# A change to a kernel

A Trainium2 kernel in raw Bass. Each change is traced through the code before it is run; then its result is given, and at the end why.

## The inputs

From the reference program:

~~~python
kernel_name = 'mk_metaformer_d2_conv_nchw1024_r4_d5f992'
~~~

The reference program's inputs, by name, type and shape:

~~~text
x: float32 [4, 256, 24, 24]
L0_conv_global_token: float32 [1, 1, 64]
L0_conv_in_proj_w: float32 [256, 64]
L0_conv_conv_w: float32 [128, 4]
L0_conv_conv_b: float32 [128]
L0_conv_x_proj_w: float32 [36, 128]
L0_conv_dt_proj_w: float32 [128, 4]
L0_conv_dt_proj_b: float32 [128]
L0_conv_A_log: float32 [128, 16]
L0_conv_D: float32 [128]
L0_conv_out_proj_w: float32 [64, 128]
L0_ffn_gate_w: float32 [8, 256]
L0_ffn_w1: float32 [8, 1024, 256]
L0_ffn_w2: float32 [8, 256, 1024]
L1_conv_global_token: float32 [1, 1, 64]
L1_conv_in_proj_w: float32 [256, 64]
L1_conv_conv_w: float32 [128, 4]
L1_conv_conv_b: float32 [128]
L1_conv_x_proj_w: float32 [36, 128]
L1_conv_dt_proj_w: float32 [128, 4]
L1_conv_dt_proj_b: float32 [128]
L1_conv_A_log: float32 [128, 16]
L1_conv_D: float32 [128]
L1_conv_out_proj_w: float32 [64, 128]
L1_ffn_gate_w: float32 [8, 256]
L1_ffn_w13_weight: float32 [8, 1024, 256]
L1_ffn_w2_weight: float32 [8, 256, 512]
~~~

## The kernel

This version passes the check below. Parts that the changes do not touch are left out, as marked.

~~~python
from contextlib import ExitStack, contextmanager
import concourse.bass as bass
from concourse import mybir
F32 = mybir.dt.float32
BF16 = mybir.dt.bfloat16
U32 = mybir.dt.uint32
ALU = mybir.AluOpType
ACT = mybir.ActivationFunctionType
AX = mybir.AxisListType.X
P = 128
BATCH, SIDE = 4, 24
PIX = SIDE * SIDE
TOK = BATCH * PIX
ROWS = 4
PT = ROWS * SIDE
T = 4 * PT
NT = TOK // PT
TPB = PIX // PT
N = 16
TAPS = 4
E = 8
# ... lines 22 to 27 left out
CN = 4
# ... lines 29 to 31 left out
BC = 96
# ... lines 33 to 38 left out
PACKW = _at
@contextmanager
def semaphores(nc):
    made = []
    def new(name):
        made.append(nc.alloc_semaphore(name))
        return made[-1]
    yield new
    nc.clear_and_free_semaphores(made)
    nc.all_engine_barrier()
def wait(eng, sem, count):
    if isinstance(count, int) and count <= 0:
        return
    eng.wait_ge(sem, count)
# ... lines 53 to 57 left out
def layer_norm(nc, m, L, eps, tok=None, loads=()):
    X, ps, ones = m["X"], m["ps"], m["ones_c"]
    seq = tok is not None
    NB = 2 * BATCH if seq else 6
    W = TOK // NB
# ... lines 63 to 68 left out
    def rows(v):
# ... lines 70 to 72 left out
    with ExitStack() as ctx:
        new = ctx.enter_context(semaphores(nc))
        sem = {k: new(f"{L}_{k}") for k in ("mean", "cent", "sq", "var", "ln", "rstd", "norm")}
        sq = ctx.enter_context(nc.sbuf_tensor(f"{L}_sq", [P, 2, 2, W], F32))
        rs = ctx.enter_context(nc.sbuf_tensor(f"{L}_rs", [P, 2, 2, W], F32))
        block = ctx.enter_context(nc.Block())
        @block.sync
        def _(sp):
            for dst, src, s in loads:
                sp.dma_start(dst, src).then_inc(s, 16)
        @block.tensor
        def _(pe):
            for q in range(NB + 1):
                if q < NB:
                    wait(pe, sem["cent"], q - 1)
                    for i in range(2):
                        mm = nc.tensor.matmul(ps[:, q % 2, 0:W], ones[:], X[:, i, q * W:(q + 1) * W],
                                              start=(i == 0), stop=(i == 1))
                    mm.then_inc(sem["mean"], 1)
                if q > 0:
                    b = q - 1
                    pe.wait_ge(sem["sq"], 2 * b + 2)
                    wait(pe, sem["ln"], b - 1)
                    for i in range(2):
                        mm = nc.tensor.matmul(ps[:, 2 + b % 2, 0:W], ones[:], sq[:, b % 2, i, :],
                                              start=(i == 0), stop=(i == 1))
                    mm.then_inc(sem["var"], 1)
        @block.vector
        def _(dve):
            if seq:
                dve.wait_ge(loads[0][2], 16)
                for b in range(BATCH):
                    nc.vector.memset(m["Xn"][:, b * IMG:b * IMG + 1], 0.0)
                    nc.vector.tensor_copy(m["Xn"][:, b * IMG + 1:b * IMG + PAD], tok)
            for q in range(NB + 1):
                if q < NB:
                    dve.wait_ge(sem["mean"], q + 1)
                    nc.vector.tensor_tensor(block_of(q), X[:, :, q * W:(q + 1) * W].rearrange(
                        "p i (h w) -> p i h w", w=IN), both(ps[:, q % 2, 0:W]), ALU.subtract
                        ).then_inc(sem["cent"], 1)
                if q > 0:
                    b = q - 1
                    dve.wait_ge(sem["rstd"], b + 1)
                    nc.vector.tensor_tensor(block_of(b), block_of(b), both(rs[:, b % 2, 0, :]), ALU.mult
                                            ).then_inc(sem["norm"], 1)
        @block.scalar
        def _(act):
            nc.scalar.preload_act_table_set(EXP_LN)
            for q in range(NB + 1):
                if q < NB:
                    act.wait_ge(sem["cent"], q + 1)
                    wait(act, sem["var"], q - 1)
                    for i in range(2):
                        nc.scalar.activation(rows(sq[:, q % 2, i, :]), block_of(q)[:, i], ACT.Square
                                             ).then_inc(sem["sq"], 1)
                if q > 0:
                    b = q - 1
                    act.wait_ge(sem["var"], b + 1)
                    wait(act, sem["norm"], b - 1)
                    nc.scalar.activation(rs[:, b % 2, 1, :], ps[:, 2 + b % 2, 0:W], ACT.Ln, bias=eps
                                         ).then_inc(sem["ln"], 1)
                    act.wait_ge(sem["ln"], b + 1)
                    nc.scalar.activation(rs[:, b % 2, 0, :], rs[:, b % 2, 1, :], ACT.Exp, scale=-0.5
                                         ).then_inc(sem["rstd"], 1)
def softplus_steps(nc, act, pool, sem, s, ps, bias, u, dt, w, k):
    def absolute():
        nc.scalar.activation(s["a"], ps, ACT.Abs, bias=bias).then_inc(sem["abs"], 1)
    def relu():
        nc.scalar.activation(s["r"], ps, ACT.Relu, bias=bias).then_inc(sem["relu"], 1)
# ... lines 142 to 152 left out
    def lost():
        pool.wait_ge(sem["g"], k + 1)
        nc.gpsimd.tensor_tensor(s["a"], s["e"], s["g"], ALU.subtract).then_inc(sem["sum"], 1)
    def add_log():
        pool.wait_ge(sem["l"], k + 1)
        pool.wait_ge(sem["sum"], 3 * k + 1)
        nc.gpsimd.tensor_tensor(s["e"], s["a"], s["l"], ALU.add).then_inc(sem["sum"], 1)
    def add_relu():
        pool.wait_ge(sem["relu"], k + 1)
        pool.wait_ge(sem["sum"], 3 * k + 2)
        nc.gpsimd.tensor_tensor(dt, s["e"], s["r"], ALU.add).then_inc(sem["sum"], 1)
    def times_u():
        pool.wait_ge(sem["sum"], 3 * k + 3)
        nc.gpsimd.tensor_tensor(w, dt, u, ALU.mult).then_inc(sem["w"], 1)
    return (absolute, relu, decayed, plus_one, minus_one, log), (lost, add_log, add_relu, times_u)
def mamba(nc, m, L, wp):
    X, Xn, ps, ident = m["X"], m["Xn"], m["ps"], m["ident"]
    def par(name, rows=P):
# ... lines 171 to 174 left out
    FOLDS = ((0, 1, 0), (1, 1, 1), (2, 0, 0), (3, 0, 1), (4, 0, 2))
    with ExitStack() as ctx:
        new = ctx.enter_context(semaphores(nc))
        def sb(name, shape, dt=F32):
            return ctx.enter_context(nc.sbuf_tensor(f"{L}_{name}", shape, dt))
        sem = {k: new(f"{L}_{k}") for k in
               "u_in z_in u zs xp abs relu e f g l sum w hi r1 mid parts b dbu da scan carry hc y yz out res".split()}
        tsem = {k: new(f"{L}_tok_{k}") for k in ("abs", "relu", "e", "f", "g", "l", "sum", "w")}
# ... lines 183 to 194 left out
        sp = {k: sb("sp_" + k, [P, T]) for k in "arefgl"}
# ... lines 196 to 218 left out
        block = ctx.enter_context(nc.Block())
        @block.tensor
        def _(pe):
            def u_in(t, img, which):
                if 0 in which:
                    wait(pe, sem["relu"], t)
                for k in which:
                    g, j, back = FOLDS[k]
                    mm = nc.tensor.matmul(ua_ps[:, j * (T // 2):(j + 1) * (T // 2)], fold[:, g, :],
                                          column(t, img, back), start=(k in (0, 2)), stop=(k in (1, 4)))
                if 4 in which:
                    mm.then_inc(sem["u_in"], 1)
            def z_in(t, img):
# ... lines 232 to 234 left out
                for j in range(2):
                    mm = nc.tensor.matmul(zb_ps[:, j * (T // 2):(j + 1) * (T // 2)], w_z[:, j, :],
                                          column(t, img, 0), start=True, stop=True)
                mm.then_inc(sem["z_in"], 1)
            def project_bc(t, r):
                pe.wait_ge(sem["u"], t + 1)
                wait(pe, sem["zs"], max(t, 1) if isinstance(t, int) else t)
                nc.tensor.matmul(zb_ps[0:BC, :], par("bc"), u[:, r, :], start=True, stop=True).then_inc(sem["xp"], 1)
# ... lines 243 to 259 left out
            def project_out(t):
                pe.wait_ge(sem["yz"], t + 1)
                for j in range(2):
                    mm = nc.tensor.matmul(zb_ps[:, 0:T // 2], w_out[:, j, :], js(yz[:])[:, j, :],
                                          start=(j == 0), stop=(j == 1))
                mm.then_inc(sem["out"], 1)
# ... lines 266 to 315 left out
        def _(act):
            def steps(t, r):
                return softplus_steps(nc, act, None, sem, {k: v[:] for k, v in sp.items()}, ua_ps, par("dt_b"),
# ... lines 319 to 329 left out
            def b_high(t):
                act.wait_ge(sem["xp"], 2 * t + 1)
                wait(act, sem["r1"], t)
                nc.scalar.copy(hi[0:BC, :], zb_ps[0:BC, :]).then_inc(sem["hi"], 1)
            def b_mid(t):
                act.wait_ge(sem["r1"], t + 1)
                wait(act, sem["parts"], t)
                nc.scalar.copy(mid[0:BC, :], r1[0:BC, :]).then_inc(sem["mid"], 1)
# ... lines 338 to 342 left out
            def decay(t, r, n):
                g = t * N + n
                if n == 0:
                    act.wait_ge(sem["sum"], 3 * t + 3)
# ... lines 347 to 354 left out
            nc.scalar.copy(w_dt[:], bank(0, P)).then_inc(s_tok, 1)
# ... lines 356 to 366 left out
            of_tok = softplus_steps(nc, act, None, tsem, {k: tok[:, 2 + q:3 + q] for q, k in enumerate("arefgl")},
# ... lines 368 to 377 left out
            def tile(t, r, more):
                for n in range(N):
                    decay(t, r, n)
                    if not more:
                        continue
                    if n == A0:
                        b_high(t + 1)
                    if n == A0 + 1:
                        dt_head(t + 1, 1 - r)
                        steps(t + 1, r)[2]()
                    if n == A0 + 2:
                        b_mid(t + 1)
                        steps(t + 1, r)[3]()
                    if n == A0 + 3:
                        steps(t + 1, r)[4]()
                    if n == A1:
                        nc.scalar.preload_act_table_set(LN)
                        steps(t + 1, r)[5]()
                        nc.scalar.preload_act_table_set(SILU)
                        if more == 2:
                            silu_u(t + 2, r)
                        silu_z(t + 1, 1 - r)
                        nc.scalar.preload_act_table_set(EXP_LN)
# ... lines 401 to 406 left out
        def _(dve):
# ... lines 408 to 420 left out
            def times_b(t, r, n):
# ... lines 422 to 426 left out
                nc.vector.tensor_tensor(dbu[:, n % NDBU, :], w[:, r, :], b_ps(n), ALU.mult).then_inc(sem["dbu"], 1)
# ... lines 428 to 436 left out
            def gate(t, r):
# ... lines 438 to 440 left out
                nc.vector.tensor_tensor(yz[:], zs[:, r, :], y_ps[r], ALU.mult).then_inc(sem["yz"], 1)
# ... lines 442 to 448 left out
            nc.vector.tensor_scalar(diagD[:], ident[:], par("D"), None, ALU.mult).then_inc(s_fold, 1)
            dve.wait_ge(s_tok, 4)
            nc.vector.tensor_scalar(ubc[:], m["ones"][:], tok[:, 0:1], None, ALU.mult).then_inc(s_tok, 1)
# ... lines 452 to 456 left out
            nc.vector.tensor_scalar(carry[:, 0, :], bank(5, N), tok[:, 9:10], None, ALU.mult).then_inc(s_tok, 1)
            dve.wait_ge(s_tok, 8)
            def tile(t, r, p, slot, last):
                for n in range(N):
                    if n + 1 < N:
                        times_b(t, r, n + 1)
                    elif not last:
                        times_b(t + 1, 1 - r, 0)
                    scan(t, n, slot)
                    if n == D_GATE and not (isinstance(t, int) and t == 0):
                        gate(t - 1, 1 - r)
                    if n == D_SPLIT and not last:
                        split_one(t + 1, 1 - r, p + 1)
                    if n == D_SPLIT + 2 and not last:
                        split_two(t + 1, 1 - r)
                    if n == D_RES and not (isinstance(t, int) and t == 0):
                        residual(t - 1)
# ... lines 474 to 485 left out
        def _(pool):
            def steps(t, r):
                return softplus_steps(nc, None, pool, sem, {k: v[:] for k, v in sp.items()}, None, None,
# ... lines 489 to 499 left out
            for step in softplus_steps(nc, None, pool, tsem, {k: tok[:, 2 + q:3 + q] for q, k in enumerate("arefgl")},
                                       None, None, tok[:, 0:1], tok[:, 8:9], tok[:, 9:10], 0)[1]:
                step()
            def tile(t, r, p, last):
                for n in range(N):
                    times_c(t, r, p, n)
                    if not last:
                        if n == P0:
                            steps(t + 1, 1 - r)[0]()
                        if n == P1:
                            steps(t + 1, 1 - r)[1]()
                        if n == P1 + 1:
                            wait(pool, sem["da"], t * N)
                            steps(t + 1, 1 - r)[2]()
                        if n == P1 + 2:
                            wait(pool, sem["dbu"], t * N)
                            steps(t + 1, 1 - r)[3]()
# ... lines 517 to 521 left out
        def _(sp_):
            def count(v):
                return v if isinstance(v, int) else sp_.to_reg(v)
            def spread_c(t, r, p):
                spread, stored, split = count(16 * p), count(16 * (p + 1)), count(t + 1)
                used = [count((t - 2) * N + (k + 1) * CN) for k in range(N // CN)]
                sp_.wait_ge(sem["r1"], split)
                for k in range(N // CN):
                    wait(sp_, s_cld[r][k], spread)
                sp_.dma_start(c_rows[r], r1[N:2 * N, :]).then_inc(s_cst[r], 16)
                sp_.wait_ge(s_cst[r], stored)
                for k in range(N // CN):
                    wait(sp_, sem["hc"], used[k])
                    src = c_rows[r, k * CN:(k + 1) * CN, :].rearrange("n t -> (n t)").unsqueeze(0).to_broadcast([P, CN * T])
                    sp_.dma_start(crep[:, r, k * CN:(k + 1) * CN, :].rearrange("p n t -> p (n t)"), src
                                  ).then_inc(s_cld[r][k], 16)
            def pair(p):
                spread_c(2 * p, 0, p)
                spread_c(2 * p + 1, 1, p)
            tile_pairs(sp_, pair)
TS = 128
KT = (2 * TOK + E * (TS - 1)) // TS
NQ = TOK // P
D = 256
KD = (KT + 1) // 2
class Chain:
    def __init__(self, eng, sem):
        self.eng, self.sem, self.n = eng, sem, 0
    def __call__(self, ins):
        self.n += 1
        ins.then_inc(self.sem, 1)
        self.eng.wait_ge(self.sem, self.n)
def route(nc, m, L, gate, grouped):
    ps, iota = m["ps"], m["iota"]
    Xn = m["Xn"][:, 0:2 * TOK].rearrange("p (q i t) -> p q i t", i=2, t=P)
    rows = m["Xn"][:, 0:2 * TOK].rearrange("p (q d) -> p q d", d=D)
    with ExitStack() as ctx:
        new = ctx.enter_context(semaphores(nc))
# ... lines 560 to 567 stand in the diff
        one = sb("one", [P, 4, NQ])
        cnt = sb("cnt", [P, 4, E])
# ... lines 570 to 575 stand in the diff
            return v.unsqueeze(2).to_broadcast([P, NQ, E])
        def per_expert(v):
            return v.unsqueeze(1).to_broadcast([P, NQ, E])
        flat = "p q e -> p (q e)"
        @block.tensor
        def _(pe):
            for q in range(NQ):
                for i in range(2):
                    mm = nc.tensor.matmul(ps[:, 0, q * E:(q + 1) * E], Xn[:, q, i, :],
                                          gate[:, i * E:(i + 1) * E], start=(i == 0), stop=(i == 1))
            mm.then_inc(sem["logit"], 1)
            for q in range(NQ):
                b = 1 + q % 4
                wait(pe, sem["rows_d"] if q % 2 else sem["rows_a"], (q - 4) // 2 + 1 if q >= 4 else 0)
                for i in range(2):
                    mm = nc.tensor.transpose(ps[:, b, i * P:(i + 1) * P], Xn[:, q, i, :], m["ident"][:])
                mm.then_inc(sem["turned"], 1)
            pe.wait_ge(sem["marks"], 1)
# ... lines 594 to 599 stand in the diff
                act.wait_ge(sem["turned"], q + 1)
                nc.scalar.copy(rows[:, q, :], ps[:, 1 + q % 4, 0:D]).then_inc(sem["rows_a"], 1)
            act.wait_ge(sem["ask_e"], 1)
            if grouped:
                nc.scalar.activation(sc[:], sc[:], ACT.Exp).then_inc(sem["expo"], 1)
            else:
                nc.scalar.activation(one[:, 1, :], one[:, 0, :], ACT.Exp).then_inc(sem["expo"], 1)
        @block.vector
        def _(dve):
            link = Chain(dve, sem["chain"])
            for q in range(1, NQ, 2):
                dve.wait_ge(sem["turned"], q + 1)
                nc.vector.tensor_copy(rows[:, q, :], ps[:, 1 + q % 4, 0:D]).then_inc(sem["rows_d"], 1)
            dve.wait_ge(sem["logit"], 1)
            link(nc.vector.tensor_copy(lg[:].rearrange(flat), ps[:, 0, 0:NQ * E]))
            def top(values):
                for q in range(NQ):
                    ins = nc.vector.max(mx[:, q, :], values[:, q, :])
# ... lines 618 to 622 left out
            if not grouped:
                top(lg)
                nc.vector.tensor_tensor(one[:, 0, :], mx[:, :, 1], mx[:, :, 0], ALU.subtract).then_inc(sem["ask_e"], 1)
                dve.wait_ge(sem["expo"], 1)
# ... lines 627 to 629 left out
            else:
                link(nc.vector.tensor_reduce(one[:, 0, :], lg[:], AX, ALU.max))
                nc.vector.tensor_tensor(sc[:], lg[:], per_token(one[:, 0, :]), ALU.subtract).then_inc(sem["ask_e"], 1)
                dve.wait_ge(sem["expo"], 1)
# ... lines 634 to 662 left out
            nc.vector.tensor_tensor(mp[:], tmp[:], ma[:], ALU.subtract).then_inc(sem["marks"], 1)
            dve.wait_ge(sem["rank"], 1)
            K = TOK // TS
            link(nc.vector.tensor_copy(cnt[:, 0, :], ps[:, 6, 0:E]))
            link(nc.vector.tensor_scalar(steps[:, 0:K], iota[:, 0:K], float(TS), None, ALU.mult))
            link(nc.vector.tensor_tensor(big[:, 0:E * K].rearrange("p (e k) -> p e k", e=E),
                                         cnt[:, 0, :].unsqueeze(2).to_broadcast([P, E, K]),
                                         steps[:, 0:K].unsqueeze(1).to_broadcast([P, E, K]), ALU.is_gt))
            link(nc.vector.tensor_reduce(cnt[:, 1, :], big[:, 0:E * K].rearrange("p (e k) -> p e k", e=E), AX, ALU.add))
            link(nc.vector.tensor_tensor_scan(cnt[:, 2, :], m["ones"][:, 0:E], cnt[:, 1, :], 0.0, ALU.mult, ALU.add))
            link(nc.vector.tensor_tensor(cnt[:, 3, :], cnt[:, 2, :], cnt[:, 1, :], ALU.subtract))
            link(nc.vector.tensor_scalar(cnt[:, 3, :], cnt[:, 3, :], float(TS), None, ALU.mult))
            link(nc.vector.tensor_tensor(big[:].rearrange("p (k e) -> p k e", e=E),
                                         cnt[:, 2, :].unsqueeze(1).to_broadcast([P, 2 * KD, E]),
                                         iota[:, 0:2 * KD].unsqueeze(2).to_broadcast([P, 2 * KD, E]), ALU.is_le))
            link(nc.vector.tensor_reduce(tef[:], big[:].rearrange("p (k e) -> p k e", e=E), AX, ALU.add))
            link(nc.vector.tensor_scalar(tef[:], tef[:], float(E - 1), None, ALU.min))
            link(nc.vector.tensor_copy(m["tile_e"][:], tef[:]))
            link(nc.vector.tensor_tensor(sc[:], ps[:, 5, 0:NQ * E].rearrange("p (q e) -> p q e", e=E),
                                         per_expert(cnt[:, 3, :]), ALU.add))
# ... lines 683 to 702 stand in the diff
    HB = FB // 2 if gated else FB
    BF = 4
    NBH = FB // BF
    NBK = 2 * NBH
    AB = 1 if gated else NBH
    with ExitStack() as ctx:
        new = ctx.enter_context(semaphores(nc))
        def sb(name, shape, dt=F32):
            return ctx.enter_context(nc.sbuf_tensor(f"{L}_{name}", shape, dt))
        def sems(name, n=2):
# ... lines 713 to 727 stand in the diff
        def loop(eng, body):
            body(0, 0)
            body(1, 1)
            with eng.Fori(1, (KD - 1) // 2) as p:
                body(2 * p, 0)
                body(2 * p + 1, 1)
            for k in range(2 * ((KD - 1) // 2), KD):
# ... lines 735 to 753 stand in the diff
            for k in range(2 * ((KD - 3) // 2), KD):
                if k + 2 < KD:
# ... lines 756 to 768 stand in the diff
                mm.then_inc(sem["turned"], 1)
            def body(k, r):
                e = [pe.value_load(m["tile_e"][0:1, bass.ds(2 * k + h, 1)], min_val=0, max_val=E - 1)
                     for h in range(tiles(k))]
                pe.wait_ge(sem["xt"], k + 1)
                for h in range(tiles(k)):
                    pe.wait_ge(sem["staged"], 2 * k + h + 1)
                    for b in range(NBH):
                        if gated:
                            wait(pe, sem["up" if b else "act"], (k - 1) * 2 + h + 1)
                        else:
                            wait(pe, sem["act"], (k - 1) * NBK + h * NBH + b + 1)
                        for f in range(BF * b, BF * (b + 1)):
                            for i in range(2):
                                mm = nc.tensor.matmul(
                                    ps[:, h * NBH + b, (f % BF) * TS:(f % BF + 1) * TS],
                                    w1_t[:, h, i, f * P:(f + 1) * P],
                                    xT[:, r, i, h, :], start=(i == 0), stop=(i == 1))
                        mm.then_inc(sem["hid"], 1)
                if not (isinstance(k, int) and k == KD - 1):
                    turn(k + 1, 1 - r)
                wait(pe, sem["yev"], k)
                for h in range(tiles(k)):
                    if gated:
                        pe.wait_ge(sem["up"], 2 * k + h + 1)
                    else:
                        pe.wait_ge(sem["act"], k * NBK + (h + 1) * NBH)
                    for f in range(HB):
                        mm = nc.tensor.matmul(ps[:, 7, h * D:(h + 1) * D], hT[:, r, h, f, :],
                                              w2[:, bass.ds(e[h], 1), f, :].rearrange("p e d -> p (e d)"),
                                              start=(f == 0), stop=(f == HB - 1))
                mm.then_inc(sem["out"], 1)
# ... lines 801 to 805 left out
        def _(act):
            def body(k, r):
                wait(act, sem["out"], k - 1)
                for h in range(tiles(k)):
                    for b in range(AB):
                        act.wait_ge(sem["hid"], k * NBK + h * NBH + b + 1)
                        dst = (gl if gated else hT)[:, r, h, BF * b:BF * (b + 1), :].rearrange("p b t -> p (b t)")
                        nc.scalar.activation(dst, ps[:, h * NBH + b, :], ACT.Silu if gated else ACT.Gelu
                                             ).then_inc(sem["act"], 1)
            loop(act, body)
        @block.vector
        def _(dve):
            def move_x(k, r):
                dve.wait_ge(sem["turned"], k + 1)
                wait(dve, sem["hid"], (k - 1) * NBK)
                nc.vector.tensor_copy(xT[:, r].rearrange("p i h t -> p (i h t)"), ps[:, 6, :]
                                      ).then_inc(sem["xt"], 1)
            def stage(k, h):
                e = dve.value_load(m["tile_e"][0:1, bass.ds(2 * k + h, 1)], min_val=0, max_val=E - 1)
                wait(dve, sem["hid"], (k - 1) * NBK + (h + 1) * NBH)
                nc.vector.tensor_copy(w1_t[:, h].rearrange("p i f -> p (i f)"),
                                      w1[:, bass.ds(e, 1)].rearrange("p e i f -> p (e i f)")).then_inc(sem["staged"], 1)
            def body(k, r):
                n = tiles(k)
                more = tiles(k + 1) if not (isinstance(k, int) and k == KD - 1) else 0
                for h in range(2):
                    if gated and h < n:
                        dve.wait_ge(sem["hid"], k * NBK + h * NBH + 2)
                        dve.wait_ge(sem["act"], 2 * k + h + 1)
                        if h == 0:
                            wait(dve, sem["out"], k - 1)
                        nc.vector.tensor_tensor(hT[:, r, h].rearrange("p b t -> p (b t)"),
                                                gl[:, r, h].rearrange("p b t -> p (b t)"),
                                                ps[:, h * NBH + 1, :], ALU.mult).then_inc(sem["up"], 1)
                    if h < more:
                        stage(k + 1, h)
                if more:
# ... lines 843 to 849 stand in the diff
            for s in loaded[0::2]:
                dve.wait_ge(s, 16)
            for h in range(2):
                stage(0, h)
            loop(dve, body)
def combine(nc, m, L):
    X, ps = m["X"], m["ps"]
    NB = 4
    with ExitStack() as ctx:
        new = ctx.enter_context(semaphores(nc))
        got = ctx.enter_context(nc.sbuf_tensor(f"{L}_got", [P, NB, 2, D], F32))
        mix = ctx.enter_context(nc.sbuf_tensor(f"{L}_mix", [P, NB, 2, D], F32))
# ... lines 862 to 880 stand in the diff
        @block.vector
        def _(dve):
            for q in range(NQ + 1):
                if q < NQ:
                    dve.wait_ge(sem["scaled"], q + 1)
                    wait(dve, sem["turned"], q - NB + 1)
                    nc.vector.scalar_tensor_tensor(out=mix[:, q % NB, 1, :], in0=got[:, q % NB, 1, :],
                                                   scalar=m["p01"][:, 1, q:q + 1], in1=mix[:, q % NB, 0, :],
                                                   op0=ALU.mult, op1=ALU.add).then_inc(sem["mixed"], 1)
                if q > 0:
                    b = q - 1
                    dve.wait_ge(sem["turned"], b + 1)
                    x = X[:, :, b * P:(b + 1) * P]
                    nc.vector.tensor_tensor(x, x, ps[:, b % 4, 0:D].rearrange("p (i t) -> p i t", i=2), ALU.add
                                            ).then_inc(sem["added"], 1)
        @block.tensor
        def _(pe):
            for q in range(NQ):
                pe.wait_ge(sem["mixed"], q + 1)
                wait(pe, sem["added"], q - 3)
                for i in range(2):
                    mm = nc.tensor.transpose(ps[:, q % 4, i * P:(i + 1) * P], mix[:, q % NB, 1, i * P:(i + 1) * P],
                                             m["ident"][:])
                mm.then_inc(sem["turned"], 1)
def program(nc, inputs, out):
    with ExitStack() as ctx:
        def sb(name, shape, dt=F32):
            return ctx.enter_context(nc.sbuf_tensor(name, shape, dt))
        m = {
            "ps": ctx.enter_context(nc.psum_tensor("ps", [P, 8, 512], F32)),
            "X": sb("X", [P, 2, TOK]),
            "Xn": sb("Xn", [P, BATCH * IMG]),
            "ident": sb("ident", [P, P]),
            "ones": sb("ones", [P, P]),
            "ones_c": sb("ones_c", [P, P]),
# ... lines 916 to 966 stand in the diff
                    nc.sbuf_tensor(f"L{layer}_w2", [P, E, HB, D], F32) as w2:
                loaded = [new(f"L{layer}_w{k}") for k in range(2 * E)]
                loads = [(w1[:, e].rearrange("p i f -> p (i f)"), inputs[f"up{layer}"][e], loaded[2 * e]) for e in range(E)] \
                    + [(w2[:, e].rearrange("p b d -> p (b d)"), inputs[f"down{layer}"][e], loaded[2 * e + 1]) for e in range(E)]
                layer_norm(nc, m, f"L{layer}t", 1e-5, loads=loads)
                route(nc, m, f"L{layer}r", gates[:, layer, :], gated)
                experts(nc, m, f"L{layer}e", w1, w2, loaded, F, gated)
            combine(nc, m, f"L{layer}s")
        with nc.Block() as block:
            @block.sync
            def _(eng):
                eng.dma_start(out, m["X"][:]).then_inc(s_out, 16)
                eng.wait_ge(s_out, 16)
def pack(np, g):
    a = np.zeros((P, PACKW), np.float32)
    def put(name, v, r0=0, c0=0):
        a[r0:r0 + v.shape[0], PACK[name][0] + c0:PACK[name][0] + c0 + v.shape[1]] = v
# ... lines 984 to 997 left out
    put("dt_b", g("dt_proj_b").reshape(P, 1))
    put("D", g("D").reshape(P, 1))
    put("A", g("A_log"))
    return a
def host_arrays(np, inputs):
    x = np.asarray(inputs["x"]).reshape(BATCH, 64, 2, 2, PIX)
    arrays = {"x": np.ascontiguousarray(x.transpose(3, 1, 2, 0, 4)).reshape(P, 2, TOK)}
    for l in range(2):
        arrays[f"pack{l}"] = pack(np, lambda k: np.asarray(inputs[f"L{l}_conv_{k}"]))
    arrays["ident"] = np.eye(P, dtype=np.float32)
    sel = np.zeros((BC, N, P), np.float32)
    for r in range(BC):
        if r % 32 < N:
            sel[r, r % 32, :] = 1
    arrays["sel"] = sel
    mask = np.zeros((P, 2), np.float32)
    mask[32:, 0] = -1
# ... lines 1015 to 1021 stand in the diff
        return np.ascontiguousarray(w.transpose(tuple(range(n - 4)) + (n - 1, n - 3, n - 2, n - 4)))
    for l, (up, down) in enumerate((("w1", "w2"), ("w13_weight", "w2_weight"))):
        arrays[f"gate{l}"] = chans_first(np.asarray(inputs[f"L{l}_ffn_gate_w"])).reshape(P, 2 * E)
        arrays[f"up{l}"] = chans_first(np.asarray(inputs[f"L{l}_ffn_{up}"])).reshape(E, P, -1)
        w2 = np.asarray(inputs[f"L{l}_ffn_{down}"])
        w2 = w2.reshape(E, 64, 2, 2, -1, P).transpose(0, 5, 4, 2, 3, 1)
        arrays[f"down{l}"] = np.ascontiguousarray(w2).reshape(E, P, -1)
    return arrays
def kernel(**inputs):
    import numpy as np
    import concourse.bacc as bacc
    from concourse.bass_utils import run_bass_kernel_spmd
    nc = bacc.Bacc("TRN2", target_bir_lowering=False, num_devices=1)
    arrays = host_arrays(np, inputs)
    aps = {k: nc.dram_tensor(f"in_{k}", a.shape, mybir.dt.from_np(a.dtype), kind="ExternalInput").ap()
           for k, a in arrays.items()}
    out = nc.dram_tensor("out", (P, 2, TOK), F32, kind="ExternalOutput").ap()
# ... lines 1039 to 1042 left out
~~~

## The check

Each version is built for the chip and then run in the instruction-level simulator with its race detector on. The run must end, and the outputs must be finite and agree with the reference within bounds. A version can fail by a data race, a semaphore race, a deadlock, NaN or inf, wrong values, a read of memory that it has not written, or a refusal by the build. The simulator fills memory that was never written with NaN and refuses most reads of bytes that still belong to an earlier tile.

## Change 1, to the kernel above

~~~diff
--- before.py
+++ after.py
@@ -560,8 +560,8 @@
         def sb(name, shape, dt=F32):
             return ctx.enter_context(nc.sbuf_tensor(f"{L}_{name}", shape, dt))
         sem = {k: new(f"{L}_{k}") for k in
-               "logit turned rows_a rows_d expo ask_e marks rank chain slots".split()}
-        s_sent = [new(f"{L}_sent{k}") for k in range(2)]
+               "logit turned rows_a rows_d expo ask_e marks rank chain match map".split()}
+        s_sent = new(f"{L}_sent")
         lg, mx, ixf, ma, mb, sc, mp, tmp = (sb(k, [P, NQ, E]) for k in ("lg", "mx", "ixf", "ma", "mb", "sc", "mp", "tmp"))
         ix = sb("ix", [P, NQ, E], U32)
         g8 = sb("g8", [P, NQ, E])
@@ -570,6 +570,13 @@
         steps = sb("steps", [P, TOK // TS])
         big = sb("big", [P, 2 * KD * E])
         tef = sb("tef", [P, 2 * KD])
+        slot = sb("slot", [P, 2, NQ], U32)
+        part = sb("part", [P, 2, 2, NQ], U32)
+        partf = sb("partf", [P, 2, 2 * NQ])
+        at_p = sb("at_p", [P, 2 * NQ, P], BF16)
+        at_k = sb("at_k", [P, 2 * NQ, KT], BF16)
+        who = sb("who", [P, 2 * NQ, 2, KT], BF16)
+        back = sb("back", [P, 4, KT])
         ones_row = m["ones"][:, 0:NQ]
         block = ctx.enter_context(nc.Block())
         def per_token(v):
@@ -594,6 +601,11 @@
             nc.tensor.matmul(ps[:, 5, 0:NQ * E], m["tri"][:], ma[:].rearrange(flat), start=True, stop=False)
             nc.tensor.matmul(ps[:, 5, 0:NQ * E], m["ones"][:], mp[:].rearrange(flat), start=False, stop=True)
             nc.tensor.matmul(ps[:, 6, 0:E], m["ones"][:], cnt[:, 3, :], start=True, stop=True).then_inc(sem["rank"], 1)
+            pe.wait_ge(sem["match"], 1)
+            for c in range(2 * NQ):
+                mm = nc.tensor.matmul(ps[:, 7, 0:2 * KT], at_p[:, c, :], who[:, c].rearrange("p a k -> p (a k)"),
+                                      start=(c == 0), stop=(c == 2 * NQ - 1))
+            mm.then_inc(sem["map"], 1)
         @block.scalar
         def _(act):
             for q in range(0, NQ, 2):
@@ -683,20 +695,40 @@
             for s, mark in ((0, lg), (1, mb)):
                 link(nc.vector.tensor_tensor(tmp[:], mark[:], sc[:], ALU.mult))
                 link(nc.vector.tensor_reduce(one[:, 2 + s, :], tmp[:], AX, ALU.add))
-                link(nc.vector.tensor_copy(m["slots"][:, s, :], one[:, 2 + s, :]))
-            nc.vector.engine_nop().then_inc(sem["slots"], 1)
-        @block.gpsimd
-        def _(pool):
-            pool.wait_ge(sem["slots"], 1)
-            pool.wait_ge(sem["rows_a"], NQ // 2)
-            pool.wait_ge(sem["rows_d"], NQ // 2)
-            for q in range(NQ):
-                for s in range(2):
-                    nc.gpsimd.indirect_dma_start(
-                        out=m["xs"], out_offset=bass.IndirectOffsetOnAxis(ap=m["slots"][:, s, q:q + 1], axis=0),
-                        in_=rows[:, q, :], in_offset=None).then_inc(s_sent[s], 16)
-            for s in range(2):
-                pool.wait_ge(s_sent[s], 16 * NQ)
+                link(nc.vector.tensor_copy(slot[:, s, :], one[:, 2 + s, :]))
+            link(nc.vector.tensor_scalar(part[:, 0], slot[:], 7, None, ALU.logical_shift_right))
+            link(nc.vector.tensor_scalar(part[:, 1], slot[:], P - 1, None, ALU.bitwise_and))
+            link(nc.vector.tensor_copy(partf[:].rearrange("p a c -> p (a c)"), part[:].rearrange("p a s q -> p (a s q)")))
+            C2 = 2 * NQ
+            nc.vector.tensor_tensor(at_p[:], iota[:].unsqueeze(1).to_broadcast([P, C2, P]),
+                                    partf[:, 1, :].unsqueeze(2).to_broadcast([P, C2, P]), ALU.is_equal)
+            link(nc.vector.tensor_tensor(at_k[:], iota[:, 0:KT].unsqueeze(1).to_broadcast([P, C2, KT]),
+                                         partf[:, 0, :].unsqueeze(2).to_broadcast([P, C2, KT]), ALU.is_equal))
+            nc.vector.tensor_tensor(who[:, :, 0, :], at_k[:], iota[:, 1:C2 + 1].unsqueeze(2).to_broadcast([P, C2, KT]), ALU.mult)
+            nc.vector.tensor_scalar(who[:, :, 1, :], at_k[:], m["row"][:], None, ALU.mult).then_inc(sem["match"], 1)
+            dve.wait_ge(sem["map"], 1)
+            link(nc.vector.tensor_copy(back[:, 3, :], ps[:, 7, KT:2 * KT]))
+            link(nc.vector.scalar_tensor_tensor(out=back[:, 0, :], in0=ps[:, 7, 0:KT], scalar=float(P), in1=back[:, 3, :],
+                                                op0=ALU.mult, op1=ALU.add))
+            link(nc.vector.tensor_scalar(back[:, 1, :], back[:, 0, :], 0.5, None, ALU.is_lt))
+            link(nc.vector.tensor_scalar(back[:, 1, :], back[:, 1, :], m["spare"][:], None, ALU.mult))
+            link(nc.vector.tensor_scalar(back[:, 0, :], back[:, 0, :], float(-P), None, ALU.add))
+            link(nc.vector.tensor_tensor(back[:, 1, :], back[:, 1, :], back[:, 0, :], ALU.add))
+            link(nc.vector.tensor_copy(m["give"][:], back[:, 1, :]))
+            link(nc.vector.tensor_scalar(back[:, 2, :], back[:, 0, :], float(TOK), None, ALU.is_ge))
+            link(nc.vector.tensor_scalar(back[:, 2, :], back[:, 2, :], float(-TOK), None, ALU.mult))
+            link(nc.vector.tensor_tensor(back[:, 2, :], back[:, 2, :], back[:, 0, :], ALU.add))
+            link(nc.vector.tensor_scalar(back[:, 2, :], back[:, 2, :], 0.0, None, ALU.max))
+            link(nc.vector.tensor_copy(m["take"][:], back[:, 2, :]))
+        @block.sync
+        def _(sp):
+            G = 6
+            for q in range(0, NQ, G):
+                sp.wait_ge(sem["rows_a"], (q + G) // 2)
+                sp.wait_ge(sem["rows_d"], (q + G) // 2)
+                sp.dma_start(m["tok_rows"][q * P:(q + G) * P, :].rearrange("(q p) d -> p q d", p=P), rows[:, q:q + G, :]
+                             ).then_inc(s_sent, 16)
+            sp.wait_ge(s_sent, 16 * (NQ // G))
 def experts(nc, m, L, w1, w2, loaded, F, gated):
     ps, ident = m["ps"], m["ident"]
     FB = F // P
@@ -713,15 +745,14 @@
             return [new(f"{L}_{name}{k}") for k in range(n)]
         s_x, s_y = sems("x"), sems("y")
         sem = {k: new(f"{L}_{k}") for k in
-               "turned xt staged hid act up out yev".split()}
+               "turned xt staged hid act up out yev take give".split()}
         xr = sb("xr", [P, 2, 2, D])
         xT = sb("xT", [P, 2, 2, 2, TS])
         hT = sb("hT", [P, 2, 2, HB, TS])
         gl = sb("gl", [P, 2, 2, HB, TS]) if gated else None
         yt = sb("yt", [P, 2, 2, D])
         w1_t = m["Xn"][:, 0:4 * F].rearrange("p (h i f) -> p h i f", h=2, i=2)
-        xs_v = m["xs"].rearrange("(k h p) d -> k p h d", h=2, p=P)
-        ys_v = m["ys"].rearrange("(k h p) d -> k p h d", h=2, p=P)
+        rows_of = {k: sb(k, [P, 2, 2], U32) for k in ("take", "give")}
         block = ctx.enter_context(nc.Block())
         def tiles(k):
             return KT % 2 if isinstance(k, int) and k == KD - 1 and KT % 2 else 2
@@ -735,19 +766,25 @@
                 body(k, k % 2)
         def times(k, r):
             return k // 2 + 1 if isinstance(k, int) else (k - r) // 2 + 1
-        @block.sync
-        def _(sp):
+        @block.gpsimd
+        def _(pool):
+            def index(name, k, r):
+                copy, n = rows_of[name], tiles(k)
+                nc.gpsimd.tensor_copy(copy[:, r, 0:n], m[name][:, bass.ds(2 * k, n)]).then_inc(sem[name], 1)
+                pool.wait_ge(sem[name], k + 1)
+                return [bass.IndirectOffsetOnAxis(ap=copy[:, r, h:h + 1], axis=0) for h in range(n)]
             def load(k, r):
-                wait(sp, sem["turned"], k - 1)
-                sp.dma_start(xr[:, r, :, :], xs_v[bass.ds(k, 1)].rearrange("k p h d -> p (k h) d")
-                             if not isinstance(k, int) else xs_v[k]).then_inc(s_x[r], 16)
+                wait(pool, sem["turned"], k - 1)
+                for h, rows in enumerate(index("take", k, r)):
+                    nc.gpsimd.indirect_dma_start(out=xr[:, r, h, :], out_offset=None, in_=m["tok_rows"], in_offset=rows).then_inc(s_x[r], 16)
             def store(k, r):
-                sp.wait_ge(sem["yev"], k + 1)
-                sp.dma_start(ys_v[bass.ds(k, 1)].rearrange("k p h d -> p (k h) d")
-                             if not isinstance(k, int) else ys_v[k], yt[:, r, :, :]).then_inc(s_y[r], 16)
+                pool.wait_ge(sem["yev"], k + 1)
+                for h, rows in enumerate(index("give", k, r)):
+                    nc.gpsimd.indirect_dma_start(out=m["ys"], out_offset=rows, in_=yt[:, r, h, :],
+                                                 in_offset=None).then_inc(s_y[r], 16)
             load(0, 0)
             load(1, 1)
-            with sp.Fori(0, (KD - 3) // 2) as p:
+            with pool.Fori(0, (KD - 3) // 2) as p:
                 for r in range(2):
                     load(2 * p + r + 2, r)
                     store(2 * p + r, r)
@@ -756,13 +793,13 @@
                     load(k + 2, k % 2)
                 store(k, k % 2)
             for r in range(2):
-                sp.wait_ge(s_y[r], 16 * ((KD - r + 1) // 2))
+                pool.wait_ge(s_y[r], 16 * sum(tiles(k) for k in range(r, KD, 2)))
         @block.tensor
         def _(pe):
             def turn(k, r):
-                pe.wait_ge(s_x[r], 16 * times(k, r))
+                pe.wait_ge(s_x[r], 32 * (times(k, r) - 1) + 16 * tiles(k))
                 wait(pe, sem["xt"], k)
-                for h in range(2):
+                for h in range(tiles(k)):
                     for i in range(2):
                         mm = nc.tensor.transpose(ps[:, 6, (2 * i + h) * P:(2 * i + h + 1) * P],
                                                  xr[:, r, h, i * P:(i + 1) * P], ident[:])
@@ -843,7 +880,7 @@
                     move_x(k + 1, 1 - r)
                 dve.wait_ge(sem["out"], k + 1)
                 if not (isinstance(k, int) and k < 2):
-                    dve.wait_ge(s_y[r], 16 * (times(k, r) - 1))
+                    dve.wait_ge(s_y[r], 32 * (times(k, r) - 1))
                 nc.vector.tensor_copy(yt[:, r, 0:n, :].rearrange("p h d -> p (h d)"), ps[:, 7, 0:n * D]
                                       ).then_inc(sem["yev"], 1)
             move_x(0, 0)
@@ -862,19 +899,16 @@
         s_got = [new(f"{L}_got{k}") for k in range(NB)]
         sem = {k: new(f"{L}_{k}") for k in "scaled mixed turned added".split()}
         block = ctx.enter_context(nc.Block())
-        @block.gpsimd
-        def _(pool):
+        @block.sync
+        def _(sp):
+            ys = m["ys"][0:2 * TOK, :].rearrange("(s q p) d -> q p s d", s=2, p=P)
             for q in range(NQ):
-                wait(pool, sem["mixed"], q - NB + 1)
-                for s in range(2):
-                    nc.gpsimd.indirect_dma_start(
-                        out=got[:, q % NB, s, :], out_offset=None, in_=m["ys"],
-                        in_offset=bass.IndirectOffsetOnAxis(ap=m["slots"][:, s, q:q + 1], axis=0)
-                        ).then_inc(s_got[q % NB], 16)
+                wait(sp, sem["mixed"], q - NB + 1)
+                sp.dma_start(got[:, q % NB, :, :], ys[q]).then_inc(s_got[q % NB], 16)
         @block.scalar
         def _(act):
             for q in range(NQ):
-                act.wait_ge(s_got[q % NB], 32 * (q // NB + 1))
+                act.wait_ge(s_got[q % NB], 16 * (q // NB + 1))
                 wait(act, sem["mixed"], q - NB + 1)
                 nc.scalar.activation(mix[:, q % NB, 0, :], got[:, q % NB, 0, :], ACT.Copy,
                                      scale=m["p01"][:, 0, q:q + 1]).then_inc(sem["scaled"], 1)
@@ -916,51 +950,44 @@
             "sel": sb("sel", [BC, N, P], BF16),
             "mask": sb("mask", [P, 2]),
             "tri": sb("tri", [P, P]),
-            "iota": sb("iota", [P, 64]),
-            "slots": sb("slots", [P, 2, NQ], U32),
+            "iota": sb("iota", [P, P]),
+            "row": sb("row", [P, 1]),
+            "spare": sb("spare", [P, 1]),
+            "take": sb("take", [P, KT], U32),
+            "give": sb("give", [P, KT], U32),
             "p01": sb("p01", [P, 2, NQ]),
             "tile_e": sb("tile_e", [P, 2 * KD], mybir.dt.int32),
-            "xs": nc.dram_tensor("slot_rows", (KD * 2 * TS, D), F32, kind="Internal").ap(),
+            "tok_rows": nc.dram_tensor("tok_rows", (TOK, D), F32, kind="Internal").ap(),
             "c_rows": nc.dram_tensor("c_rows", (2, N, T), F32, kind="Internal").ap(),
-            "ys": nc.dram_tensor("slot_results", (KD * 2 * TS, D), F32, kind="Internal").ap(),
+            "ys": nc.dram_tensor("results", (2 * TOK + P, D), F32, kind="Internal").ap(),
         }
-        wp = sb("wp", [P, PACKW])
         gates = sb("gates", [P, 2, 2 * E])
-        s_load = [ctx.enter_context(nc.semaphore(f"load{k}")) for k in range(8)]
-        s_zero = ctx.enter_context(nc.semaphore("zeroed"))
+        s_load = [ctx.enter_context(nc.semaphore(f"load{k}")) for k in range(10)]
         s_one = ctx.enter_context(nc.semaphore("one"))
         s_out = ctx.enter_context(nc.semaphore("stored"))
-        with nc.sbuf_tensor("sel_f", [BC, N, P], F32) as sel_f, nc.sbuf_tensor("zero", [P, 2048], F32) as zero, nc.Block() as block:
+        with nc.sbuf_tensor("sel_f", [BC, N, P], F32) as sel_f, nc.Block() as block:
             @block.sync
             def _(eng):
                 loads = [(m["X"][:], inputs["x"]), (m["ident"][:], inputs["ident"]), (sel_f[:], inputs["sel"]),
                          (m["mask"][:], inputs["mask"]),
                          (m["tri"][:], inputs["tri"]), (m["iota"][:], inputs["iota"]), (gates[:, 0, :], inputs["gate0"]),
-                         (gates[:, 1, :], inputs["gate1"])]
+                         (gates[:, 1, :], inputs["gate1"]), (m["row"][:], inputs["row"]), (m["spare"][:], inputs["spare"])]
                 for s, (dst, src) in zip(s_load, loads):
                     eng.dma_start(dst, src).then_inc(s, 16)
-                eng.wait_ge(s_one, 3)
-                rows = 2048 // D * P
-                for a in range(0, KD * 2 * TS, rows):
-                    b = min(a + rows, KD * 2 * TS)
-                    eng.dma_start(m["xs"][a:b, :].rearrange("(p r) d -> p (r d)", p=P), zero[:, 0:(b - a) // P * D]
-                                  ).then_inc(s_zero, 16)
                 for s in s_load:
                     eng.wait_ge(s, 16)
-                eng.wait_ge(s_zero, 16 * -(-KD * 2 * TS // rows))
             @block.vector
             def _(eng):
-                nc.vector.memset(zero[:], 0.0).then_inc(s_one, 1)
                 nc.vector.memset(m["ones"][:], 1.0).then_inc(s_one, 1)
                 nc.vector.memset(m["ones_c"][:], 1.0 / 256).then_inc(s_one, 1)
                 eng.wait_ge(s_load[2], 16)
                 nc.vector.tensor_copy(m["sel"][:], sel_f[:]).then_inc(s_one, 1)
         a, b = PACK["tok"]
         for layer, gated in enumerate((False, True)):
-            with semaphores(nc) as new:
+            with nc.sbuf_tensor(f"L{layer}_wp", [P, PACKW], F32) as wp, semaphores(nc) as new:
                 layer_norm(nc, m, f"L{layer}c", 1e-6, wp[:, a:b],
                            [(wp[:], inputs[f"pack{layer}"], new(f"L{layer}_pack"))])
-            mamba(nc, m, f"L{layer}", wp)
+                mamba(nc, m, f"L{layer}", wp)
             F = 1024
             HB = F // P // (2 if gated else 1)
             with semaphores(nc) as new, nc.sbuf_tensor(f"L{layer}_w1", [P, E, 2, F], F32) as w1, \
@@ -1015,7 +1042,9 @@
     mask[64:, 1] = -1
     arrays["mask"] = mask
     arrays["tri"] = np.triu(np.ones((P, P), np.float32), 1)
-    arrays["iota"] = np.tile(np.arange(64, dtype=np.float32), (P, 1))
+    arrays["iota"] = np.tile(np.arange(P, dtype=np.float32), (P, 1))
+    arrays["row"] = np.arange(P, dtype=np.float32).reshape(P, 1)
+    arrays["spare"] = arrays["row"] + np.float32(2 * TOK + P)
     def chans_first(w):
         w = w.reshape(w.shape[:-1] + (64, 2, 2))
         n = w.ndim
~~~

### Trace

1. The diff, in order.
- Route names: "slots" goes, "match" and "map" come. `s_sent` becomes one semaphore.
- Route tensors: `slot`, `part`, `partf`, `at_p`, `at_k`, `who`, `back`.
- Route PE: 36 matmuls into `ps[:, 7, 0:2 * KT]`.
- Route DVE: slot numbers are inverted into `m["take"]` and `m["give"]`. The Pool scatter is replaced by three SP stores to `tok_rows`.
- Experts: Pool gathers by `take` and scatters by `give`. The counts on `s_x` and `s_y` change, and `turn` covers `tiles(k)`.
- Combine: one plain SP load per q.
- Program: wider `iota`, new `row` and `spare`, `ys` of 2*TOK+P rows, no zeroing, `wp` per layer.
- Host: the matching arrays.

2. Constants. TOK=2304, NQ=18, KT=(4608+1016)//128=43, KD=22, C2=36. `tiles(21)` is 1.

3. Does the inversion give correct rows? `at_p[p,c,m]` is 1 where m equals slot & 127, and `at_k` marks slot >> 7. `who[:, :, 0, :]` carries c+1 (at most 36) and the other half carries the row (at most 127). Both are exact in bf16. A filled slot yields 128*(c+1)+row, and adding -P gives c*128+row. With c=s*18+q this is s*2304+q*128+row. An empty slot yields 0, then -128, and `give` becomes -128+(row+4608+128)=4608+row, at most 4735 of 4736 rows. `take` subtracts 2304 where the value is at least 2304, and the max turns -128 into 0. All indices are in bounds.

4. Is each operand ready and legal? `partf`, `at_k` and the `back` steps are chained by `link`. `at_p` and the first `who` half carry no increment of their own. The Trainium skill calls VectorE's queue strict FIFO, so the later `match` increment follows both. The matmul takes bf16 operands, [128,128] by [128,86], into one bank. The `scalar_tensor_tensor` has one PSUM input. `slot` and `part` are U32 for the shift and mask. PE waits for `match`, which follows `rank`, and DVE waits for `map`, so there is no cycle. No other printed route line uses bank 7.

5. Space. Route tensors: old 4608+576+576+288+128+72+1408+176=7832 bytes; new 144+288+288+9216+3096+6192+688=19912; together 27744. Layer 0 experts already needed 4096+4096+16384+4096=28672 beside the same w1 and w2, with the persistent `wp` also held. Route is therefore not the peak. Persistent growth outside `wp` is about 460 bytes. The mamba total cannot be formed from the printed lines.

6. Token rows. For q=0, 6, 12 SP waits for 3, 6, 9 on both row semaphores; each engine copies nine rows. The final wait is 16*3=48, the total of all stores, before experts' `stage` overwrites `Xn`. `rows[:, q:q+6, :]` matches the (q p) d view.

7. Can gathers meet a wrong `s_x` count? `load(0)` and `load(1)` add 32 each. Turn 0 waits for 32*0+32, and turn 2 waits for 64. Turn 21 waits for 32*10+16=336; k=1..19 gave 320 and the one-tile load adds 16. The next load on a slot waits for `turned` at k-1, meaning turn k-2 has seen its full count, so no later increment can fill an earlier wait.

8. Index copies. Pool's `tensor_copy` is followed by `pool.wait_ge(sem[name], k + 1)` before the DMA reads it. The `take` copy for k=2 waits for turn 0, hence for the old gather. For `give`, `yev` at k+1 follows DVE's wait of 32*(times-1) on `s_y[r]`: 32 for k=2, 320 for k=20 and k=21. The old scatter is done before its offsets or `yt` change. Pool's loop has p=0..8 and loads up to k=19, columns 38 and 39; the static tail loads 20 and 21, the last with column 42 alone. Final waits are 16*22=352 and 16*21=336, equal to the issued totals.

9. Last tile. `turn(21)` writes only h=0 of bank 6, while `move_x` copies all 512 columns. The h=1 columns hold turn 20's transposes, so they are written memory. Body 21 consumes only h=0.

10. Do two scatters hit the same DRAM row? Within one DMA the spare rows 4608+p are distinct. Between DMAs they are not: two empty slots at partition p in different tiles share row 4608+p. The h=0 and h=1 scatters of a pair go out without a wait between them. With uneven expert counts the used tiles number about 40, so tiles 40 to 42 may be wholly padding and overlap. The Trainium skill states that DMAs through one engine are not ordered. These writes are a real unordered overlap on those rows. Their values are never read, because combine takes only `m["ys"][0:2 * TOK, :]`. Whether the check counts overlapping indirect writes depends on how it resolves run-time offsets, which no printed line shows.

11. Combine. Every row s*2304+q*128+p is written by exactly one filled slot. `ys[q]` is [P,2,256], matching `got`. The wait 16*(q//4+1) matches one DMA per use; `mixed` protects reuse.

12. Program. `row` and `spare` are loaded and waited for among ten loads. The removed `s_one` wait by SP never covered the fourth increment, `sel`, so the setup Block's end already carried that ordering; the memsets now rest on it as well. `wp` stays allocated through mamba. DVE waits for the pack DMA inside `layer_norm`, whose `semaphores` exit ends in `nc.all_engine_barrier()` before mamba reads `wp`. Removing the zeroing is safe because gathers read only written token rows.

13. Weighing. Indices, counts, reuse and route's space close on the lines quoted. The riskiest new access is the scatter into the spare rows. For every row that matters it is closed by the unique `give` values and the final `s_y` waits; on the discarded rows the overlap remains and could be reported as a data race. Since it cannot affect an output and its visibility hangs on run-time offsets, a pass is the likelier forecast, with a data race as the main alternative.

Verdict before the run: it passes the check (chance of passing: 68 in 100).

### Result

The version failed with a data race.

~~~text
RaceCondition: Single-core race (core 0)
WRITE(results) without proper synchronization with prior op WRITE(results) that updates L0e_y1 to 304, but this WRITE only waited on L0e_y1 >= 288 since its last clear or decrement (399 increments before that are not counted). Both are SDMA packets (numbered per (queue, engine) ring, over the whole run, in the order their producers registered them): prior is packet #81 on SWDGE queue 0 (qPoolDynamic) engine 4; current is packet #82 on SWDGE queue 0 (qPoolDynamic) engine 4: same ring (engine 4), but no packet from #81 up to (not including) #82 carries DMB or WB, and a bit on the later packet it [cut]
Prior Instruction I-3770 :  PL DMACopy out=[dt.float32@results_set:[[256, 4736], [1, 256]]] in=[dt.float32@L0e_yt_set+512:[[1024, 128], [1, 256]], dt.uint32@L0e_give_set+2:[[4, 128], [1, 1]], R[Pool_last_index_3768]] queue=qPoolDynamic mode=Copy oob_is_err=True cce_op=AluOpType.bypass single_packet=False ant_dge_precooked=False  update:S[L0e_y1]+=16
Current Instruction I-3773 :  PL DMACopy out=[dt.float32@results_set:[[256, 4736], [1, 256]]] in=[dt.float32@L0e_yt_set+768:[[1024, 128], [1, 256]], dt.uint32@L0e_give_set+3:[[4, 128], [1, 1]], R[Pool_last_index_3771]] queue=qPoolDynamic mode=Copy oob_is_err=True cce_op=AluOpType.bypass single_packet=False ant_dge_precooked=False  update:S[L0e_y1]+=16
~~~

## Trying a fix

Step 10 found it. L0e_y1 at 288 counts k=1 to 17; the prior write, reaching 304, is the k=19, h=0 scatter (tile 38), and the current one is h=1 (tile 39). Both use spare rows 4608+p. Each tile needs its own spare rows, because one ring does not order writes.

~~~diff
--- before.py
+++ after.py
@@ -712,5 +712,7 @@
                                                 op0=ALU.mult, op1=ALU.add))
             link(nc.vector.tensor_scalar(back[:, 1, :], back[:, 0, :], 0.5, None, ALU.is_lt))
-            link(nc.vector.tensor_scalar(back[:, 1, :], back[:, 1, :], m["spare"][:], None, ALU.mult))
+            link(nc.vector.tensor_scalar(back[:, 2, :], iota[:, 0:KT], float(P), None, ALU.mult))
+            link(nc.vector.tensor_scalar(back[:, 2, :], back[:, 2, :], m["spare"][:], None, ALU.add))
+            link(nc.vector.tensor_tensor(back[:, 1, :], back[:, 1, :], back[:, 2, :], ALU.mult))
             link(nc.vector.tensor_scalar(back[:, 0, :], back[:, 0, :], float(-P), None, ALU.add))
             link(nc.vector.tensor_tensor(back[:, 1, :], back[:, 1, :], back[:, 0, :], ALU.add))
@@ -960,5 +962,5 @@
             "tok_rows": nc.dram_tensor("tok_rows", (TOK, D), F32, kind="Internal").ap(),
             "c_rows": nc.dram_tensor("c_rows", (2, N, T), F32, kind="Internal").ap(),
-            "ys": nc.dram_tensor("results", (2 * TOK + P, D), F32, kind="Internal").ap(),
+            "ys": nc.dram_tensor("results", (2 * TOK + KT * P, D), F32, kind="Internal").ap(),
         }
         gates = sb("gates", [P, 2, 2 * E])
~~~

An empty slot of tile t at partition p now goes to row 4608+128*t+p, at most 10111 of 10112 rows, so no two scatters of a layer share a row. The values are exact in fp32. `back[:, 2, :]` is free at that point, every new step is linked, and SBUF does not grow. The earlier pairs passed unflagged, so the detector seems to resolve offsets. Later code in both layers, not yet reached by the run, is the remaining risk. Chance of passing: 85 in 100.

The patched version passed the check.

The run confirms that a separate spare row for each empty slot clears the race for the check; the patched version was not run on a chip. The patch cures the fault for the check and adds no wait between scatters. It gives up 5376 more rows of `results` and two more linked VectorE steps. "Each tile needs its own spare rows" is too strong: a completion wait between scatters that share a row would also order them. "k=1 to 17" holds for the odd k.

## Why change 1 failed

The deciding rule is in the Trainium skill's page on DMA: two DMAs through the same engine are not ordered, and only the completion semaphore orders them. Within one ring a write after an earlier write is not ordered.

Before the change each tile pair was stored by plain DMA into its own block of `ys`, `ys_v[k]`, so padding slots never shared a row.

A chip's output would not suffer: combine reads only `m["ys"][0:2 * TOK, :]`, and the spare rows are never read (not run).

On a chip. Only the checker objects to this; by the code and the pages no harm to the result on a chip follows (not run).

The trace in hindsight. Step 10 found the fault and then excused it because "Their values are never read", and step 13 because visibility "hangs on run-time offsets". The check lists a data race as a failure with no exception for bytes that are never read, and it executes the kernel, so the offsets are known when the scatters run. KT*TS = 5504 slots against 2*TOK = 4608 filled slots (two per token) leaves 896 empty slots over 128 spare rows, so the sharing is certain; only whether two unordered scatters share a row depends on the counts. Step 13 let that outweigh the stated rule.

The counts of steps 5, 7 and 8 recount correctly.

To carry over. When padding rows of an indirect scatter are sent to a shared dump area, count the padding slots against the dump rows and check for a completion wait between scatters that can share one. An unordered write to a row nobody reads is still a data race under this check.
